# Prologue overlap distance, an early Gelu on the scalar engine, and a last-batch drain split into two halves

A Trainium2 kernel in raw Bass, reviewed for correctness before it was run.

## The reference

~~~python
import numpy as np
import jax
import jax.numpy as jnp
def _softmax(x, axis=-1):
    return jax.nn.softmax(x, axis=axis)
def _gelu(x):
    return jax.nn.gelu(x, approximate=True)
def _silu(x):
    return jax.nn.silu(x)
def _sigmoid(x):
    return jax.nn.sigmoid(x)
def _layernorm(x, axis=-1, eps=1e-05):
    m = jnp.mean(x, axis=axis, keepdims=True)
    v = jnp.var(x, axis=axis, keepdims=True)
    return (x - m) / jnp.sqrt(v + eps)
def _scatter_add(tgt, idx, src, axis=0):
    return tgt.at[idx].add(src)
def _segment_sum(src, seg, n):
    return jax.ops.segment_sum(src, seg, n)
kernel_name = 'mk_lm_tower_d1_tok_ids512_r4_daef8a'
def setup_inputs(seed: int=0):
    np.random.seed(seed)
    _w = jnp.asarray
    def _rec_inputs():
        import jax
        import jax.numpy as jnp
        _rk = jax.random.key(seed)
        x = jax.random.randint(jax.random.fold_in(_rk, 1), (8, 512), 0, 24991, jnp.int32)
        return x
    x = _rec_inputs()
    def _L0_tok_setup():
        import jax, jax.numpy as jnp
        import numpy as np
        VOCAB = 25000
        HIDDEN = 128
        NUM_CLUSTERS = 64
        B, S = (8, 512)
        key = jax.random.key(seed)
        k1, k2, k3, k4, k5 = jax.random.split(key, 5)
        return {'location_ids': jax.random.randint(k1, (B, S), 0, VOCAB), 'fine_embed_w': jax.random.normal(k2, (VOCAB, HIDDEN // 2), dtype=jnp.float32), 'coarse_embed_w': jax.random.normal(k3, (NUM_CLUSTERS, HIDDEN // 2), dtype=jnp.float32), 'loc_to_cluster_w': jax.random.normal(k4, (NUM_CLUSTERS, VOCAB), dtype=jnp.float32), 'loc_to_cluster_b': jax.random.normal(k5, (NUM_CLUSTERS,), dtype=jnp.float32)}
    _L0_tok_all = _L0_tok_setup()
    _L0_tok_in = {k: v for k, v in _L0_tok_all.items() if k in ('fine_embed_w', 'coarse_embed_w', 'loc_to_cluster_w', 'loc_to_cluster_b')}
    del _L0_tok_all
    def _L0_attn_setup():
        import jax, jax.numpy as jnp
        import numpy as np
        EPS = 1.1920929e-07
        def _rms_norm(x):
            return x * jax.lax.rsqrt(jnp.mean(jnp.square(x), axis=-1, keepdims=True) + EPS)
        key = jax.random.key(seed)
        ks = jax.random.split(key, 10)
        B, T, V, C, NB = (4, 1024, 128, 128, 64)
        s = 0.02
        return {'x': jax.random.normal(ks[0], (B, T, V), dtype=jnp.float32), 'basis': jax.random.normal(ks[1], (V, 2 * NB), dtype=jnp.float32), 'q_coeffs': jax.random.normal(ks[2], (C, 2 * NB), dtype=jnp.float32) * s, 'k_coeffs': jax.random.normal(ks[3], (C, 2 * NB), dtype=jnp.float32) * s, 'v_coeffs': jax.random.normal(ks[4], (C, 2 * NB), dtype=jnp.float32) * s, 'o_coeffs': jax.random.normal(ks[5], (C, 2 * NB), dtype=jnp.float32) * s, 'decay_logit': jnp.float32(3.0), 'mem_out_scale': jnp.float32(0.1), 'read_coeffs': jax.random.normal(ks[6], (C, 2 * NB), dtype=jnp.float32) * s, 'write_coeffs': jax.random.normal(ks[7], (C, 2 * NB), dtype=jnp.float32) * s, 'channel_mix': jax.random.normal(ks[8], (C, C), dtype=jnp.float32) * s, 'bias': jnp.zeros((C,), dtype=jnp.float32), 'op_out_scale': jnp.float32(0.1), 'mem_scale': jnp.ones((1,), dtype=jnp.float32), 'op_scale': jnp.ones((1,), dtype=jnp.float32)}
    _L0_attn_all = _L0_attn_setup()
    _L0_attn_in = {k: v for k, v in _L0_attn_all.items() if k in ('basis', 'q_coeffs', 'k_coeffs', 'v_coeffs', 'o_coeffs', 'decay_logit', 'mem_out_scale', 'read_coeffs', 'write_coeffs', 'channel_mix', 'bias', 'op_out_scale', 'mem_scale', 'op_scale')}
    del _L0_attn_all
    def _L0_ffn_setup():
        import jax, jax.numpy as jnp
        import numpy as np
        TOP_K = 6
        CAP_FACTOR = 2.0
        key = jax.random.key(seed)
        ks = jax.random.split(key, 9)
        B, S, D, F, E, SH = (4, 512, 128, 64, 64, 2)
        return {'x': jax.random.normal(ks[0], (B, S, D), jnp.float32), 'router_w': jax.random.normal(ks[1], (E, D), jnp.float32) * 0.02, 'bias': jnp.zeros((E,), jnp.float32), 'shared_w_gate': jax.random.normal(ks[2], (SH, F, D), jnp.float32) * 0.02, 'shared_w_up': jax.random.normal(ks[3], (SH, F, D), jnp.float32) * 0.02, 'shared_w_down': jax.random.normal(ks[4], (SH, D, F), jnp.float32) * 0.02, 'w_gate': jax.random.normal(ks[5], (E, F, D), jnp.float32) * 0.02, 'w_up': jax.random.normal(ks[6], (E, F, D), jnp.float32) * 0.02, 'w_down': jax.random.normal(ks[7], (E, D, F), jnp.float32) * 0.02}
    _L0_ffn_all = _L0_ffn_setup()
    _L0_ffn_in = {k: v for k, v in _L0_ffn_all.items() if k in ('router_w', 'bias', 'shared_w_gate', 'shared_w_up', 'shared_w_down', 'w_gate', 'w_up', 'w_down')}
    del _L0_ffn_all
    return {'x': x, 'L0_tok_fine_embed_w': _L0_tok_in['fine_embed_w'], 'L0_tok_coarse_embed_w': _L0_tok_in['coarse_embed_w'], 'L0_tok_loc_to_cluster_w': _L0_tok_in['loc_to_cluster_w'], 'L0_tok_loc_to_cluster_b': _L0_tok_in['loc_to_cluster_b'], 'L0_attn_basis': _L0_attn_in['basis'], 'L0_attn_q_coeffs': _L0_attn_in['q_coeffs'], 'L0_attn_k_coeffs': _L0_attn_in['k_coeffs'], 'L0_attn_v_coeffs': _L0_attn_in['v_coeffs'], 'L0_attn_o_coeffs': _L0_attn_in['o_coeffs'], 'L0_attn_decay_logit': _L0_attn_in['decay_logit'], 'L0_attn_mem_out_scale': _L0_attn_in['mem_out_scale'], 'L0_attn_read_coeffs': _L0_attn_in['read_coeffs'], 'L0_attn_write_coeffs': _L0_attn_in['write_coeffs'], 'L0_attn_channel_mix': _L0_attn_in['channel_mix'], 'L0_attn_bias': _L0_attn_in['bias'], 'L0_attn_op_out_scale': _L0_attn_in['op_out_scale'], 'L0_attn_mem_scale': _L0_attn_in['mem_scale'], 'L0_attn_op_scale': _L0_attn_in['op_scale'], 'L0_ffn_router_w': _L0_ffn_in['router_w'], 'L0_ffn_bias': _L0_ffn_in['bias'], 'L0_ffn_shared_w_gate': _L0_ffn_in['shared_w_gate'], 'L0_ffn_shared_w_up': _L0_ffn_in['shared_w_up'], 'L0_ffn_shared_w_down': _L0_ffn_in['shared_w_down'], 'L0_ffn_w_gate': _L0_ffn_in['w_gate'], 'L0_ffn_w_up': _L0_ffn_in['w_up'], 'L0_ffn_w_down': _L0_ffn_in['w_down']}
def reference(x, L0_tok_fine_embed_w, L0_tok_coarse_embed_w, L0_tok_loc_to_cluster_w, L0_tok_loc_to_cluster_b, L0_attn_basis, L0_attn_q_coeffs, L0_attn_k_coeffs, L0_attn_v_coeffs, L0_attn_o_coeffs, L0_attn_decay_logit, L0_attn_mem_out_scale, L0_attn_read_coeffs, L0_attn_write_coeffs, L0_attn_channel_mix, L0_attn_bias, L0_attn_op_out_scale, L0_attn_mem_scale, L0_attn_op_scale, L0_ffn_router_w, L0_ffn_bias, L0_ffn_shared_w_gate, L0_ffn_shared_w_up, L0_ffn_shared_w_down, L0_ffn_w_gate, L0_ffn_w_up, L0_ffn_w_down):
    import jax
    import jax.numpy as jnp
    def _L0_tok_ref(location_ids, fine_embed_w, coarse_embed_w, loc_to_cluster_w, loc_to_cluster_b):
        import jax, jax.numpy as jnp
        import numpy as np
        VOCAB = 25000
        HIDDEN = 128
        NUM_CLUSTERS = 64
        B, S = (8, 512)
        fine_emb = fine_embed_w[location_ids]
        cluster_logits = loc_to_cluster_w.T[location_ids] + loc_to_cluster_b
        cluster_dist = jax.nn.softmax(cluster_logits, axis=-1)
        coarse_emb = jnp.einsum('bsc,ch->bsh', cluster_dist, coarse_embed_w)
        return jnp.concatenate([fine_emb, coarse_emb], axis=-1)
    def _L0_attn_ref(x, basis, q_coeffs, k_coeffs, v_coeffs, o_coeffs, decay_logit, mem_out_scale, read_coeffs, write_coeffs, channel_mix, bias, op_out_scale, mem_scale, op_scale):
        import jax, jax.numpy as jnp
        import numpy as np
        EPS = 1.1920929e-07
        def _rms_norm(x):
            return x * jax.lax.rsqrt(jnp.mean(jnp.square(x), axis=-1, keepdims=True) + EPS)
        B, T, V = x.shape
        dt = x.dtype
        xn = _rms_norm(x)
        q_w = basis @ q_coeffs.T
        k_w = basis @ k_coeffs.T
        v_w = basis @ v_coeffs.T
        o_w = basis @ o_coeffs.T
        q = xn @ q_w
        k = xn @ k_w
        v = xn @ v_w
        scores = jnp.einsum('btc,bsc->bts', q, k)
        decay = jax.nn.sigmoid(decay_logit)
        pos = jnp.arange(T)
        diff = pos[None, :] - pos[:, None]
        expn = jnp.maximum(diff - 1, 0).astype(dt)
        decay_w = jnp.power(decay.astype(dt), expn) * (diff > 0).astype(dt)
        retrieved = jnp.einsum('bts,bsc->btc', scores * decay_w[None], v)
        mem_out = retrieved @ o_w.T * mem_out_scale.astype(dt)
        x = x + mem_scale.astype(dt) * mem_out
        xn2 = _rms_norm(x)
        read_w = jax.nn.softmax(basis @ read_coeffs.T, axis=0).astype(dt)
        vals = xn2 @ read_w @ channel_mix.astype(dt) + bias.astype(dt)
        vals = jax.nn.gelu(vals, approximate=False)
        write_w = (basis @ write_coeffs.T).astype(dt)
        op_out = vals @ write_w.T * op_out_scale.astype(dt)
        return x + op_scale.astype(dt) * op_out
    def _L0_ffn_ref(x, router_w, bias, shared_w_gate, shared_w_up, shared_w_down, w_gate, w_up, w_down):
        import jax, jax.numpy as jnp
        import numpy as np
        TOP_K = 6
        CAP_FACTOR = 2.0
        B, S, D = x.shape
        E = router_w.shape[0]
        K = TOP_K
        N = B * S
        C = max(1, int(N * K * CAP_FACTOR / E))
        router_logits = jnp.einsum('bsd,ed->bse', x, router_w) + bias
        hg = jnp.einsum('bsd,efd->bsef', x, shared_w_gate)
        hu = jnp.einsum('bsd,efd->bsef', x, shared_w_up)
        shared_out = jnp.einsum('bsef,edf->bsd', jax.nn.silu(hg) * hu, shared_w_down)
        shared_out = shared_out / shared_w_gate.shape[0]
        router_probs = jax.nn.softmax(router_logits, axis=-1)
        topk_p, topk_i = jax.lax.top_k(router_probs, K)
        topk_p = topk_p / (jnp.sum(topk_p, axis=-1, keepdims=True) + 1e-09)
        x_flat = x.reshape(N, D)
        flat_e = topk_i.reshape(-1)
        flat_g = topk_p.reshape(-1)
        token_ids = jnp.repeat(jnp.arange(N), K)
        order = jnp.argsort(flat_e)
        se = flat_e[order]
        st = token_ids[order]
        sg = flat_g[order]
        M = se.shape[0]
        pos = jnp.arange(M)
        is_first = jnp.concatenate([jnp.ones((1,), bool), se[1:] != se[:-1]])
        group_starts = jax.lax.cummax(pos * is_first.astype(pos.dtype))
        slot = pos - group_starts
        valid = slot < C
        safe_slot = jnp.where(valid, slot, C)
        expert_in = jnp.zeros((E, C + 1, D), x.dtype).at[se, safe_slot].set(x_flat[st])
        expert_gate = jnp.zeros((E, C + 1), x.dtype).at[se, safe_slot].set(sg)
        expert_tok = jnp.full((E, C + 1), N, jnp.int32).at[se, safe_slot].set(st.astype(jnp.int32))
        expert_mask = jnp.zeros((E, C + 1), bool).at[se, safe_slot].set(valid)
        expert_in = expert_in[:, :C]
        expert_gate = expert_gate[:, :C]
        expert_tok = expert_tok[:, :C]
        expert_mask = expert_mask[:, :C]
        hg = jnp.einsum('ecd,efd->ecf', expert_in, w_gate)
        hu = jnp.einsum('ecd,efd->ecf', expert_in, w_up)
        expert_out = jnp.einsum('ecf,edf->ecd', jax.nn.silu(hg) * hu, w_down)
        fm = expert_mask.reshape(-1)
        dst = jnp.where(fm, expert_tok.reshape(-1), N)
        fg = jnp.where(fm, expert_gate.reshape(-1), jnp.zeros((), x.dtype))
        sparse = jax.ops.segment_sum(fg[:, None] * expert_out.reshape(-1, D), dst, num_segments=N + 1)[:N]
        return shared_out + sparse.reshape(B, S, D)
    h = _L0_tok_ref(x, L0_tok_fine_embed_w, L0_tok_coarse_embed_w, L0_tok_loc_to_cluster_w, L0_tok_loc_to_cluster_b)
    h = h + _L0_attn_ref(_layernorm(h, axis=-1), L0_attn_basis, L0_attn_q_coeffs, L0_attn_k_coeffs, L0_attn_v_coeffs, L0_attn_o_coeffs, L0_attn_decay_logit, L0_attn_mem_out_scale, L0_attn_read_coeffs, L0_attn_write_coeffs, L0_attn_channel_mix, L0_attn_bias, L0_attn_op_out_scale, L0_attn_mem_scale, L0_attn_op_scale)
    h = h + _L0_ffn_ref(_layernorm(h, axis=-1), L0_ffn_router_w, L0_ffn_bias, L0_ffn_shared_w_gate, L0_ffn_shared_w_up, L0_ffn_shared_w_down, L0_ffn_w_gate, L0_ffn_w_up, L0_ffn_w_down)
    return h
_drawn_inputs = setup_inputs
def setup_inputs(seed=0):
    import zlib
    import numpy as np
    out = dict(_drawn_inputs(seed))
    spreads = {'L0_attn_bias': (0.0, 2.0), 'L0_ffn_bias': (0.0, 2.0)}
    factors = {'L0_attn_read_coeffs': 64.0,
     'L0_attn_write_coeffs': 64.0,
     'L0_attn_channel_mix': 64.0,
     'L0_ffn_router_w': 64.0,
     'L0_ffn_shared_w_gate': 55.229,
     'L0_ffn_shared_w_up': 49.945,
     'L0_ffn_shared_w_down': 49.42,
     'L0_ffn_w_gate': 64.0,
     'L0_ffn_w_up': 64.0,
     'L0_ffn_w_down': 64.0}
    for name, (base, spread) in spreads.items():
        noise = np.random.default_rng([zlib.crc32(name.encode()), seed]).standard_normal(out[name].shape)
        drawn = base * np.exp(spread * noise) if base else spread * noise
        out[name] = jnp.asarray(drawn.astype(out[name].dtype))
    for name, factor in factors.items():
        out[name] = (out[name] * factor).astype(out[name].dtype)
    return out
~~~

## The kernel before

This version passed the check below.

Parts that the change does not touch are left out, as marked.

~~~python
from contextlib import ExitStack
import concourse.bass as bass
from concourse import mybir
F32 = mybir.dt.float32
F32R = mybir.dt.float32r
I32 = mybir.dt.int32
ALU = mybir.AluOpType
ACT = mybir.ActivationFunctionType
AX = mybir.AxisListType
P = 128
BATCHES, SEQ = 8, 512
TILES = SEQ // P
HALF = 64
CLUSTERS = 64
D = 128
C = 128
EXPERTS, F, TOP = 64, 64, 6
SHARED = 2
CAPACITY = int(BATCHES * SEQ * TOP * 2.0 / EXPERTS)
ROUTED_PAIRS = EXPERTS // 2
PAIRS = ROUTED_PAIRS + SHARED // 2
RMS_EPS, LN_EPS, GATE_EPS = 1.1920929e-07, 1e-05, 1e-09
SENTINEL = 2.0
RING = 6
GATE_RING = 4
LAG = 4
SPLIT_LAG, SPLIT_RING = 2, 2
SPLITS = PAIRS // 2
DOWN_HI_AT, DOWN_LO_AT = 10, PAIRS + 1
GATHER_AT = (1, 2, 3, 4)
DVE_AT = dict(xn=0, xn_lo=2, x1=5, xn_dec=5, y_lo=4, scores=6, state=6, x2=8, result=10, logits=9, xn2=11, exp_sum=12,
              h=15, bn1=16, h2=17, bn3=17, mv1=18, x3=19, x3_lo=21, router=24, prob=26, top=27, chosen=28, gates=29,
              taken=31)
PE_AT = dict(xn_t=1, y=3, z_scores=5, state=6, mem=7, out=8, exp_t=11, xn2_t=12, vals=13, coarse=14, op=16, x3_t=20,
             router=23, gates_t=30)
ACT_AT = dict(xn_hi=2, y_hi=4, z=6, ffn_t=5, squares=9, squares2=10, cluster_exp=10, exp_t=12, xn2_t=13, vals=14,
              x3_hi=21, router_exp=24)
POOL_AT = dict(inv2=10, hx=12, inv3=18, inv1=20)
STORE_AT = 14
SQUARES = ("basis", "q", "k", "v", "o", "read", "write", "mix")
PREP = ("qk_in", "vo_in", "qk_t", "vo_t", "read_e", "read_s", "ones", "above", "mask_t", "powers_t", "to_end")
CHUNK = 11
CHUNKS = (("gate", 0, "hid0", None, -20, 3),
          ("up", 0, "rows", None, -20, 10),
          ("gate", CHUNK, "hid1", None, 3, 14),
          ("up", CHUNK, "later", None, 5, 14),
          ("gate", 2 * CHUNK, "own0", None, 5, PAIRS + 6),
          ("up", 2 * CHUNK, "own1", None, 7, PAIRS + 9))
CHUNK_OF = {(n, p0): k for k, (n, p0, *_) in enumerate(CHUNKS)}
SHIFT = 3
AHEAD = 2
def build(nc, ids, table, coarse_w, square_w, small_cols, small_rows, gate_t, up_t, down_t, out):
    ctx = ExitStack()
    with ctx:
        def sb(name, shape, dt=F32):
            return ctx.enter_context(nc.sbuf_tensor(name, shape, dt))
        sems = {}
        def sem(name):
            if name not in sems:
                sems[name] = ctx.enter_context(nc.semaphore(name))
            return sems[name]
        idx = sb("idx", [P, BATCHES * TILES], I32)
        rows = sb("rows", [P, CLUSTERS + EXPERTS + 5])
        cluster_b_row = rows[:, 0:CLUSTERS]
        router_b_row = rows[:, CLUSTERS:CLUSTERS + EXPERTS]
        scalars = rows[:, CLUSTERS + EXPERTS:]
        coarse_sb = sb("coarse_sb", [CLUSTERS, HALF])
        cols = sb("cols", [P, EXPERTS + 1])
        router_w = cols[:, 0:EXPERTS]
        bias_col = cols[:, EXPERTS:]
        shared = sb("shared", [P, (len(SQUARES) + len(PREP)) * P])
        squares = shared[:, 0:len(SQUARES) * P]
        small_w = {n: squares[:, k * P:k * P + P] for k, n in enumerate(SQUARES)}
        basis = small_w["basis"]
        (qk_in, vo_in, qk_t, vo_t, read_e, read_s,
         ones,
         above,
         mask_t,
         powers_t,
         to_end
         ) = (shared[:, k * P:k * P + P] for k in range(len(SQUARES), len(SQUARES) + len(PREP)))
        x2, x2_sq, hx, scores = (shared[:, k * SEQ:k * SEQ + SEQ].rearrange("p (t d) -> p t d", t=TILES)
                                 for k in range(4))
        xn_dec = shared[:, 4 * SEQ:4 * SEQ + (TILES - 1) * P].rearrange("p (t d) -> p t d", t=TILES - 1)
        w_hi = {n: sb(f"{n}_hi", [P, PAIRS, P], F32R) for n in ("gate", "up")}
        w_lo = {n: sb(f"{n}_lo", [P, PAIRS, P], F32R) for n in ("gate", "up")}
        w_down = sb("w_down", [P, PAIRS, P])
        down_hi = sb("down_hi", [P, SPLITS, P], F32R)
        down_lo = sb("down_lo", [P, SPLITS, P], F32R)
        ident = sb("ident", [P, P])
        decay_full = sb("decay_full", [P, P])
        decay_mask = sb("decay_mask", [P, P])
        decay_out = sb("decay_out", [P, P])
        decay_cols = sb("decay_cols", [P, 2])
        sig = sb("sig", [P, 1])
        mem_mul = sb("mem_mul", [P, 1])
        op_mul = sb("op_mul", [P, 1])
        neg_half = sb("neg_half", [P, 2 * TILES])
        ones_row = sb("ones_row", [EXPERTS, SEQ])
        qk_hi = sb("qk_hi", [P, P], F32R)
        qk_lo = sb("qk_lo", [P, P], F32R)
        vo_y_hi = sb("vo_y_hi", [P, (1 + TILES) * P], F32R)
        vo_y_lo = sb("vo_y_lo", [P, (1 + TILES) * P], F32R)
        read_stat = sb("read_stat", [P, 4])
        read_mix = sb("read_mix", [P, P])
        write_w = sb("write_w", [P, P])
        emb = [sb(f"emb{i}", [P, TILES, D]) for i in range(2)]
        lg = sb("lg", [P, TILES, CLUSTERS])
        soft = sb("soft", [P, 3, TILES])
        bn1 = sb("bn1", [P, TILES, 6])
        mv1 = sb("mv1", [P, TILES, 2])
        var1 = sb("var1", [P, 2, TILES])
        inv1 = sb("inv1", [P, 2, TILES])
        x1 = sb("x1", [P, TILES, D])
        xn = sb("xn", [P, TILES, D])
        xn2_t = sb("xn2_t", [P, SEQ])
        vals = sb("vals", [P, SEQ])
        turns = sb("turns", [P, 2 * (TILES - 1) * P])
        y_dec, state = (turns[:, k * (TILES - 1) * P:(k + 1) * (TILES - 1) * P]
                        .rearrange("p (t d) -> p t d", t=TILES - 1) for k in range(2))
# ... lines 121 to 125 left out
        xn2 = xn
        later = sb("later", [P, 3, SEQ])
        ffn_t = later[:, 0, :]
        result, h2_1 = (later[:, k, :].rearrange("p (t d) -> p t d", t=TILES) for k in (1, 2))
        h2 = [sb("h2_0", [P, TILES, D]), h2_1]
        bn3 = sb("bn3", [P, TILES, 6])
        mv3 = sb("mv3", [P, TILES, 2])
        var3 = sb("var3", [P, TILES])
        inv3 = sb("inv3", [P, TILES])
        x3, x3_t = xn, xn2_t
        x3_hi = [sb(f"x3_hi{i}", [P, SEQ], F32R) for i in range(2)]
        x3_lo = [sb(f"x3_lo{i}", [P, SEQ], F32R) for i in range(2)]
        xn_hi, xn_lo = x3_hi, x3_lo
        rl = turns[:, 0:TILES * EXPERTS].rearrange("p (t e) -> p t e", t=TILES)
# ... lines 140 to 158 left out
        gates_dram = nc.dram_tensor("gates_dram", (BATCHES, EXPERTS, SEQ), F32, kind="Internal").ap()
        def bank(name):
            return ctx.enter_context(nc.psum_tensor(name, [P, 512], F32))
# ... lines 162 to 164 left out
        bank_f = [bank(f"bank_f{i}") for i in range(2)]
        def tiles(b):
            return b[:, :].rearrange("p (t d) -> p t d", t=TILES)
        def z_scores(k):
# ... lines 169 to 205 left out
        def gate_row_loads(sp, b, r):
# ... lines 207 to 216 left out
            for k in range(2):
                sp.dma_start(gate_rows[k * F:(k + 1) * F, row, :],
                             src[k:k + 1, :].to_broadcast([F, SEQ])).then_inc(sem(f"gate_rows{row}"), 16)
        def sync_sequence(sp, b, par, late, early):
            for p in range(PAIRS):
                if p:
                    gate_row_loads(sp, b, p - 1)
                if p == STORE_AT and b:
                    store(sp, b - 1)
            if late:
                store_gates(sp, b + 1)
        def store_gates(sp, b):
            sp.wait_ge(sem("gates_t"), b + 1)
            sp.dma_start(gates_dram[b], gates_t[:, :]).then_inc(sem("gates_stored"), 16)
        def store(sp, b):
            sp.wait_ge(sem("result"), b + 1)
            sp.dma_start(out_v[b], result[:, :, :]).then_inc(sem("stored"), 16)
        @block.sync
        def _(sp):
            sp.dma_start(idx[:, :], ids).then_inc(sem("idx"), 16)
            sp.dma_start(rows[:, :], small_rows.to_broadcast([P, CLUSTERS + EXPERTS + 5])).then_inc(sem("rows"), 16)
            sp.dma_start(squares, square_w).then_inc(sem("squares"), 16)
            sp.dma_start(cols[:, :], small_cols).then_inc(sem("cols"), 16)
            sp.dma_start(coarse_sb[:, :], coarse_w).then_inc(sem("coarse_w"), 16)
            sources = {"gate": gate_t, "up": up_t}
            sp.wait_ge(sem("gathered0"), 16 * TILES)
            for k, (n, p0, buffer, before, _, _) in enumerate(CHUNKS):
                if before is not None:
                    sp.wait_ge(sem(f"split_lo{before}"), 1)
                sp.dma_start(raw[buffer], sources[n][:, p0:p0 + CHUNK, :]).then_inc(sem(f"raw{k}"), 16)
            for p0 in range(0, PAIRS, CHUNK):
                sp.dma_start(w_down[:, p0:p0 + CHUNK, :], down_t[:, p0:p0 + CHUNK, :]).then_inc(sem("w_down"), 16)
            store_gates(sp, 0)
            sequences(sp, lambda *a: sync_sequence(sp, *a))
            store(sp, BATCHES - 1)
            sp.wait_ge(sem("stored"), 16 * BATCHES + 16)
            sp.wait_ge(sem("gates_stored"), 16 * BATCHES)
        def pe_late(pe, b, par, p, early):
            f0, f1 = bank_f
            if p == PE_AT["xn_t"]:
                pe.wait_ge(sem("xn"), b + 1)
                wait(pe, "gates_t", b)
                for t in range(TILES):
                    last = pe.transpose(f0[:, t * P:t * P + P], xn[:, t, :], ident[:, :])
                last.then_inc(sem("pe_xn_t"), 1)
            if p == PE_AT["y"]:
                pe.wait_ge(sem("xn_hi"), b + 1)
                pe.wait_ge(sem("xn_lo"), b + 1)
                pe.matmul(f1[:, :], qk_hi[:, :], xn_hi[par][:, :], start=True, stop=False)
                pe.matmul(f1[:, :], qk_lo[:, :], xn_hi[par][:, :], start=False, stop=False)
                pe.matmul(f1[:, :], qk_hi[:, :], xn_lo[par][:, :], start=False, stop=True).then_inc(sem("pe_y"), 1)
            if p == PE_AT["z_scores"]:
                pe.wait_ge(sem("y_hi"), b + 1)
                pe.wait_ge(sem("y_lo"), b + 1)
                for t in range(TILES):
                    o = bank_f[t // 2][:, (t % 2) * 2 * P:(t % 2 + 1) * 2 * P]
                    c = slice(t * P, t * P + P)
                    hi, lo = (w[:, :].rearrange("p (k d) -> p k d", d=P)[:, 0:t + 2:t + 1, :] for w in (vo_y_hi, vo_y_lo))
                    pe.matmul(o, xn_hi[par][:, c], hi, start=(t % 2 == 0), stop=False, skip_group_check=True)
                    pe.matmul(o, xn_lo[par][:, c], hi, start=False, stop=False, skip_group_check=True)
# ... lines 277 to 296 left out
            if p == PE_AT["xn2_t"]:
                pe.wait_ge(sem("xn2"), b + 1)
                wait(pe, "result", b - 1)
                for t in range(TILES):
                    last = pe.transpose(f0[:, t * P:t * P + P], xn2[:, t, :], ident[:, :])
# ... lines 302 to 326 left out
            if p == PE_AT["gates_t"]:
# ... lines 328 to 331 left out
                last.then_inc(sem("pe_gates_t"), 1)
        def pe_early(pe, b, p, banks=bank_f):
            f0, f1 = banks
            if p == PE_AT["exp_t"]:
# ... lines 336 to 347 left out
        def down(pe, b, par, p):
# ... lines 349 to 353 left out
            if is_split(p):
# ... lines 355 to 360 left out
                pe.wait_ge(sem("hid_lo"), split_count(b, p))
                pe.matmul(y, down_hi[:, j, :], hid_lo[:, k, :], start=False, stop=False).then_inc(sem("down_done"), 1)
            else:
                pe.wait_ge(sem("gated"), q + 1)
                pe.matmul(y, w_down[:, p, :], hid[:, slot(par, p), :], start=(p == 0),
                          stop=(p == PAIRS - 1)).then_inc(sem("down_done"), 1)
        def gate_up(pe, b, par, p):
            q = PAIRS * b + p
# ... lines 369 to 372 left out
            for name, banks, freed in (("gate", bank_g, "silu"), ("up", bank_u, "up_used")):
# ... lines 374 to 377 left out
                pe.matmul(o, w_hi[name][:, p, :], x3_lo[par][:, :], start=False,
                          stop=True).then_inc(sem("pe_" + name), 1)
        def pe_out(pe, b):
            pe.wait_ge(sem("ffn_t"), b + 1)
            for t in range(TILES):
                last = pe.transpose(bank_f[0][:, t * P:t * P + P], ffn_t[:, t * P:t * P + P], ident[:, :])
            last.then_inc(sem("pe_out"), 1)
        def pe_sequence(pe, b, par, late, early):
            first = b == 0
# ... lines 387 to 400 left out
        def _(pe):
            f0, f1 = bank_f
            pe.wait_ge(sem("squares"), 16)
            pe.matmul(f0[:, 0:P], small_w["q"][:, :], small_w["k"][:, :], start=True, stop=True)
# ... lines 405 to 408 left out
            pe.matmul(f0[:, 3 * P:4 * P], small_w["write"][:, :], basis[:, :], start=True, stop=True,
                      skip_group_check=True).then_inc(sem("pe_prep"), 1)
            pe.wait_ge(sem("ident"), 2)
            pe.wait_ge(sem("powers"), 3)
            pe.transpose(bank_g[0][:, 0:P], mask_t[:, :], ident[:, :])
            pe.matmul(bank_g[0][:, P:2 * P], to_end[:, :], ident[:, :], start=True, stop=True, skip_group_check=True)
            pe.matmul(bank_g[0][:, 2 * P:2 * P + 1], powers_t[:, :], ident[:, 0:1], start=True, stop=True,
                      skip_group_check=True).then_inc(sem("pe_powers"), 1)
            pe.wait_ge(sem("prep1"), 1)
            pe.matmul(f1[:, 0:P], qk_in[:, :], basis[:, :], start=True, stop=True)
            pe.matmul(f1[:, P:2 * P], vo_in[:, :], basis[:, :], start=True, stop=True,
                      skip_group_check=True).then_inc(sem("pe_prep"), 1)
            pe.wait_ge(sem("coarse_w"), 16)
            for p in range(PAIRS):
                pe_early(pe, 0, p, bank_y)
            pe.wait_ge(sem("prep2"), 1)
            pe.matmul(f0[:, 0:P], qk_t[:, :], basis[:, :], start=True, stop=True, skip_group_check=True)
            pe.matmul(f0[:, P:2 * P], vo_t[:, :], basis[:, :], start=True, stop=True, skip_group_check=True)
            pe.matmul(f0[:, 2 * P:3 * P], read_s[:, :], small_w["mix"][:, :], start=True, stop=True,
                      skip_group_check=True).then_inc(sem("pe_prep"), 1)
            pe.wait_ge(sem("prep3"), 1)
            pe.wait_ge(sem("cols"), 16)
            for p in range(PAIRS):
                if p == PE_AT["gates_t"]:
                    pe.wait_ge(sem("x3_hi"), 1)
                    pe.wait_ge(sem("x3_lo"), 1)
                    for k in range(AHEAD):
                        gate_up(pe, 0, 0, k)
                pe_late(pe, 0, 0, p, False)
                pe_early(pe, 1, p - SHIFT, bank_y)
            sequences(pe, lambda *a: pe_sequence(pe, *a))
            last = BATCHES - 1
            for p in range(PAIRS - LAG, PAIRS):
                down(pe, last, 1, p)
            pe_out(pe, last)
        def act_late(act, b, par, p):
            f0, f1 = bank_f
            if p == ACT_AT["xn_hi"]:
                act.wait_ge(sem("pe_xn_t"), b + 1)
                act.activation(xn_hi[par][:, :], f0[:, :], ACT.Copy).then_inc(sem("xn_hi"), 1)
            if p == ACT_AT["y_hi"]:
                act.wait_ge(sem("pe_y"), b + 1)
                act.activation(vo_y_hi[:, P:], f1[:, :], ACT.Copy).then_inc(sem("y_hi"), 1)
            if p == ACT_AT["z"]:
                act.wait_ge(sem("pe_z_scores"), b + 1)
                for k in range(2):
                    act.activation(z[:, 2 * k:2 * k + 2, :], z_scores(k)[:, :, 0, :], ACT.Copy).then_inc(sem("z"), 1)
            if p in (ACT_AT["squares"], ACT_AT["squares2"]):
                first = 0 if p == ACT_AT["squares"] else TILES // 2
                act.wait_ge(sem("x2"), b + 1)
                for t in range(first, first + TILES // 2):
                    act.activation(x2_sq[:, t, :], x2[:, t, :], ACT.Square,
                                   accum_out=ss2[:, t:t + 1]).then_inc(sem("x2_squares"), 1)
            if p == ACT_AT["xn2_t"]:
                act.wait_ge(sem("pe_xn2_t"), b + 1)
                act.activation(xn2_t[:, :], f0[:, :], ACT.Copy).then_inc(sem("xn2_t"), 1)
            if p == ACT_AT["vals"]:
                act.wait_ge(sem("pe_vals"), b + 1)
                act.activation(vals[:, :], f1[:, :], ACT.Gelu, bias=bias_col[:, 0:1]).then_inc(sem("vals"), 1)
            if p == ACT_AT["x3_hi"]:
                act.wait_ge(sem("pe_x3_t"), b + 1)
                act.activation(x3_t[:, :], f1[:, :], ACT.Copy).then_inc(sem("x3_t"), 1)
                act.activation(x3_hi[par][:, :], f1[:, :], ACT.Copy).then_inc(sem("x3_hi"), 1)
            if p == ACT_AT["router_exp"]:
                act.wait_ge(sem("router_logits"), b + 1)
                act.activation(rl[:, :, :], rl[:, :, :], ACT.Exp).then_inc(sem("router_exp"), 1)
        def act_early(act, b, p, banks=bank_f):
            if p == ACT_AT["cluster_exp"]:
                act.wait_ge(sem("cluster_logits"), b + 1)
                act.activation(lg[:, :, :], lg[:, :, :], ACT.Exp).then_inc(sem("cluster_exp"), 1)
            if p == ACT_AT["exp_t"]:
                act.wait_ge(sem("pe_exp_t"), b + 1)
                act.activation(lge_t, banks[1][0:CLUSTERS, :], ACT.Copy).then_inc(sem("exp_t"), 1)
        def act_silu(act, b, par, p):
            q = PAIRS * b + p
            act.wait_ge(sem("pe_gate"), q + 1)
            if b == 0 and p in (0, RING // 2):
                staging_free(act, "hid1" if p else "hid0")
            wait(act, "down_done", q - RING + 1)
            act.activation(hid[:, slot(par, p), :], bank_g[(p + par) % 2][:, :], ACT.Silu).then_inc(sem("silu"), 1)
        def act_hi(act, b, par, p):
            q = PAIRS * b + p
            act.wait_ge(sem("gated"), q + 1)
            wait(act, "down_done", q - 2 * SPLIT_RING + 1)
            act.activation(hid_hi[:, (p // 2) % SPLIT_RING, :], hid[:, slot(par, p), :], ACT.Copy)\
               .then_inc(sem("hid_hi"), 1)
        def act_copy_out(act, b, par):
            act.wait_ge(sem("down_done"), PAIRS * b + PAIRS)
            act.activation(ffn_t, bank_y[par][:, :], ACT.Copy).then_inc(sem("ffn_t"), 1)
        def act_sequence(act, b, par, late, early):
            first = b == 0
            for p in range(PAIRS):
                if p == ACT_AT["ffn_t"] and not first:
                    act_copy_out(act, b - 1, 1 - par)
                if late:
                    act_late(act, b + 1, 1 - par, p)
# ... lines 505 to 511 left out
                elif not first and p < SPLIT_LAG and is_split(p - SPLIT_LAG + PAIRS):
                    act_hi(act, b - 1, 1 - par, p - SPLIT_LAG + PAIRS)
        def split_hi(act, at):
            for k, (n, p0, buffer, _, hi_at, _) in enumerate(CHUNKS):
                if hi_at == at:
                    act.wait_ge(sem(f"raw{k}"), 16)
                    act.activation(w_hi[n][:, p0:p0 + CHUNK, :], raw[buffer], ACT.Copy).then_inc(sem(f"split_hi{k}"), 1)
        @block.scalar
        def _(act):
            act.wait_ge(sem("rows"), 16)
            act.activation(sig[:, :], scalars[:, 0:1], ACT.Sigmoid).then_inc(sem("sigmoid"), 1)
            act.wait_ge(sem("read_shifted"), 1)
            act.activation(read_e[:, :], read_s[:, :], ACT.Exp, accum_out=read_stat[:, 1:2])\
               .then_inc(sem("read_exp"), 1)
            for p in range(PAIRS):
                act_early(act, 0, p, bank_y)
                split_hi(act, p - PAIRS)
            for p in range(PAIRS):
                act_late(act, 0, 0, p)
                act_early(act, 1, p - SHIFT, bank_y)
                split_hi(act, p)
                if p == DOWN_HI_AT:
                    act.wait_ge(sem("w_down"), 16 * (PAIRS // CHUNK))
                    act.activation(down_hi[:, :, :], odd_pairs(w_down), ACT.Copy).then_inc(sem("down_hi"), 1)
            sequences(act, lambda *a: act_sequence(act, *a))
            last = BATCHES - 1
            for p in range(PAIRS - SPLIT_LAG, PAIRS):
                if is_split(p):
                    act_hi(act, last, 1, p)
            act_copy_out(act, last, 1)
        def dve_late(dve, b, par, p):
            f0, f1 = bank_f
            if p == DVE_AT["xn"]:
                dve.wait_ge(sem("inv1"), b + 1)
                for t in range(TILES):
                    last = dve.tensor_scalar(xn[:, t, :], emb[par][:, t, :], mv1[:, t, 0:1], inv1[:, 1, t:t + 1],
                                             ALU.subtract, ALU.mult)
                last.then_inc(sem("xn"), 1)
            if p == DVE_AT["x1"]:
                for t in range(TILES):
                    last = dve.tensor_scalar(x1[:, t, :], emb[par][:, t, :], mv1[:, t, 0:1], inv1[:, 0, t:t + 1],
                                             ALU.subtract, ALU.mult)
                last.then_inc(sem("x1"), 1)
            if p == DVE_AT["xn_dec"]:
                dve.wait_ge(sem("xn"), b + 1)
                dve.tensor_scalar(xn_dec[:, :, :], xn[:, 1:TILES, :], decay_cols[:, 0:1], None, ALU.mult)\
                   .then_inc(sem("xn_dec"), 1)
            if p == DVE_AT["xn_lo"]:
                dve.wait_ge(sem("xn_hi"), b + 1)
                dve.tensor_tensor(xn_lo[par][:, :], f0[:, :], xn_hi[par][:, :].bitcast(F32), ALU.subtract)\
                   .then_inc(sem("xn_lo"), 1)
            if p == DVE_AT["y_lo"]:
                dve.wait_ge(sem("y_hi"), b + 1)
                dve.tensor_tensor(vo_y_lo[:, P:], f1[:, :], vo_y_hi[:, P:].bitcast(F32), ALU.subtract)
# ... lines 566 to 594 left out
            if p == DVE_AT["h2"]:
                dve.wait_ge(sem("pe_op"), b + 1)
                dve.wait_ge(sem("hx"), b + 1)
                dve.scalar_tensor_tensor(h2[par][:, :, :], tiles(f0), op_mul[:, 0:1], hx[:, :, :], ALU.mult, ALU.add)\
                   .then_inc(sem("h2"), 1)
            if p == DVE_AT["bn3"]:
                dve.wait_ge(sem("h2"), b + 1)
                for t in range(TILES):
                    dve.bn_stats(bn3[:, t, :], h2[par][:, t, :]).then_inc(sem("bn3"), 1)
                dve.wait_ge(sem("bn3"), TILES * b + TILES)
                alone(dve, "dve_passed")
# ... lines 606 to 608 left out
                dve.wait_ge(sem("mv3"), b + 1)
                dve.tensor_scalar(var3[:, :], mv3[:, :, 1], LN_EPS, None, ALU.add).then_inc(sem("var3"), 1)
            if p == DVE_AT["x3"]:
                dve.wait_ge(sem("inv3"), b + 1)
# ... lines 613 to 630 left out
            if p == DVE_AT["prob"]:
                dve.wait_ge(sem("router_exp"), b + 1)
                dve.tensor_reduce(rstat[:, 1, :], rl[:, :, :], AX.X, ALU.add).then_inc(sem("re_sum"), 1)
                dve.wait_ge(sem("re_sum"), b + 1)
                dve.reciprocal(rstat[:, 2, :], rstat[:, 1, :]).then_inc(sem("re_inv"), 1)
# ... lines 636 to 638 left out
            if p == DVE_AT["top"]:
# ... lines 640 to 643 left out
                dve.wait_ge(sem("top8"), TILES * b + TILES)
                dve.tensor_reduce(tstat[:, 0, :], top8[:, :, 2:], AX.X, ALU.add).then_inc(sem("top_sum"), 1)
                dve.wait_ge(sem("top_sum"), b + 1)
                dve.tensor_scalar(tstat[:, 1, :], tstat[:, 0, :], GATE_EPS, None, ALU.add).then_inc(sem("top_eps"), 1)
            if p == DVE_AT["chosen"]:
                for t in range(TILES):
# ... lines 650 to 662 left out
            if p == DVE_AT["taken"]:
                first = b == 0
                if not first:
                    dve.wait_ge(sem("taken"), b)
                    dve.tensor_copy(taken_end[:, :], taken[:, SEQ - 1:SEQ]).then_inc(sem("taken_end"), 1)
                    dve.wait_ge(sem("taken_end"), b)
                dve.wait_ge(sem("pe_gates_t"), b + 1)
# ... lines 670 to 674 left out
                dve.scalar_tensor_tensor(gates_t[:, :], taken[:, :], float(CAPACITY), f1[EXPERTS:, :],
                                         ALU.is_le, ALU.mult).then_inc(sem("gates_t"), 1)
        def dve_early(dve, b, par, p, use, banks=bank_f):
            e = emb[par]
            if p == DVE_AT["logits"]:
                dve.wait_ge(sem(f"gathered{par}"), 16 * TILES * use)
                dve.tensor_tensor(lg[:, :, :], e[:, :, HALF:D],
                                  cluster_b_row[:, :].unsqueeze(1).to_broadcast([P, TILES, CLUSTERS]),
                                  ALU.add).then_inc(sem("lg"), 1)
                dve.wait_ge(sem("lg"), b + 1)
                dve.tensor_reduce(soft[:, 0, :], lg[:, :, :], AX.X, ALU.max).then_inc(sem("lg_max"), 1)
# ... lines 686 to 688 left out
            if p == DVE_AT["exp_sum"]:
                dve.wait_ge(sem("cluster_exp"), b + 1)
                dve.tensor_reduce(soft[:, 1, :], lg[:, :, :], AX.X, ALU.add).then_inc(sem("lg_sum"), 1)
                dve.wait_ge(sem("lg_sum"), b + 1)
                dve.reciprocal(soft[:, 2, :], soft[:, 1, :]).then_inc(sem("lg_inv"), 1)
# ... lines 694 to 719 left out
        def dve_lo(dve, b, par, p):
            k = (p // 2) % SPLIT_RING
            dve.wait_ge(sem("hid_hi"), split_count(b, p))
            dve.tensor_tensor(hid_lo[:, k, :], hid[:, slot(par, p), :], hid_hi[:, k, :].bitcast(F32), ALU.subtract)\
               .then_inc(sem("hid_lo"), 1)
        def dve_out(dve, b, par):
            dve.wait_ge(sem("pe_out"), b + 1)
            dve.wait_ge(sem("stored"), 16 * b + 16)
            dve.tensor_tensor(result[:, :, :], tiles(bank_f[0]), h2[par][:, :, :], ALU.add).then_inc(sem("result"), 1)
        def dve_sequence(dve, b, par, late, early):
            first = b == 0
# ... lines 731 to 745 left out
        def _(dve):
# ... lines 747 to 749 left out
            dve.memset(prob[:, :, 0:2], SENTINEL).then_inc(sem("sentinel"), 1)
            dve.wait_ge(sem("sigmoid"), 1)
            dve.wait_ge(sem("ones"), 2)
            dve.tensor_scalar(decay_full[:, :], ones[:, :], sig[:, 0:1], None, ALU.mult).then_inc(sem("decay_full"), 1)
            dve.wait_ge(sem("decay_full"), 1)
            dve.wait_ge(sem("above"), 2)
            dve.wait_ge(sem("ident"), 2)
            dve.tensor_tensor_scan(mask_t[:, :], decay_full[:, :], above[:, :], 0.0, ALU.mult, ALU.add)\
                .then_inc(sem("powers"), 1)
# ... lines 759 to 762 left out
            dve.wait_ge(sem("pe_prep"), 1)
            dve.tensor_reduce(read_stat[:, 0:1], bank_f[0][:, 2 * P:3 * P], AX.X, ALU.max).then_inc(sem("read_max"), 1)
            dve.tensor_copy(qk_in[:, :], bank_f[0][:, 0:P])
            dve.tensor_copy(vo_in[:, :], bank_f[0][:, P:2 * P])
            dve.tensor_copy(write_w[:, :], bank_f[0][:, 3 * P:4 * P]).then_inc(sem("prep1"), 1)
            dve.wait_ge(sem("read_max"), 1)
            dve.tensor_scalar(read_s[:, :], bank_f[0][:, 2 * P:3 * P], read_stat[:, 0:1], None, ALU.subtract)\
               .then_inc(sem("read_shifted"), 1)
            for p in range(PAIRS):
                dve_early(dve, 0, 0, p, 1, bank_y)
                if p == DVE_AT["logits"]:
                    dve.wait_ge(sem("pe_prep"), 2)
                    dve.tensor_copy(qk_t[:, :], bank_f[1][:, 0:P])
                    dve.tensor_copy(vo_t[:, :], bank_f[1][:, P:2 * P])
                    dve.wait_ge(sem("read_exp"), 1)
                    dve.reciprocal(read_stat[:, 2:3], read_stat[:, 1:2]).then_inc(sem("read_inv"), 1)
                    dve.wait_ge(sem("read_inv"), 1)
                    dve.tensor_scalar(read_s[:, :], read_e[:, :], read_stat[:, 2:3], None, ALU.mult).then_inc(sem("prep2"), 1)
                if p == DVE_AT["mv1"]:
                    dve.wait_ge(sem("pe_prep"), 3)
                    dve.tensor_copy(qk_hi[:, :], bank_f[0][:, 0:P])
                    dve.tensor_copy(vo_y_hi[:, 0:P], bank_f[0][:, P:2 * P]).then_inc(sem("weights_hi"), 1)
                    dve.wait_ge(sem("weights_hi"), 1)
                    dve.tensor_tensor(qk_lo[:, :], bank_f[0][:, 0:P], qk_hi[:, :].bitcast(F32), ALU.subtract)
                    dve.tensor_tensor(vo_y_lo[:, 0:P], bank_f[0][:, P:2 * P], vo_y_hi[:, 0:P].bitcast(F32), ALU.subtract)
                    dve.tensor_copy(read_mix[:, :], bank_f[0][:, 2 * P:3 * P]).then_inc(sem("prep3"), 1)
                    dve.wait_ge(sem("rows"), 16)
                    dve.tensor_tensor(mem_mul[:, :], scalars[:, 1:2], scalars[:, 3:4], ALU.mult).then_inc(sem("muls"), 1)
                    dve.tensor_tensor(op_mul[:, :], scalars[:, 2:3], scalars[:, 4:5], ALU.mult).then_inc(sem("muls"), 1)
                    dve.wait_ge(sem("sentinel"), 1)
                    dve.wait_ge(sem("muls"), 2)
                    dve.wait_ge(sem("pe_powers"), 1)
                    dve.tensor_copy(decay_mask[:, :], bank_g[0][:, 0:P])
                    dve.tensor_copy(decay_out[:, :], bank_g[0][:, P:2 * P]).then_inc(sem("decays"), 1)
                    dve.tensor_copy(decay_cols[:, 0:1], bank_g[0][:, 2 * P:2 * P + 1]).then_inc(sem("decays"), 1)
                    dve.wait_ge(sem("decays"), 2)
                    dve.tensor_tensor(decay_cols[:, 1:2], decay_out[:, 0:1], decay_full[:, 0:1], ALU.mult)\
                        .then_inc(sem("decays"), 1)
            dve.wait_ge(sem("decays"), 3)
            for p in range(PAIRS):
                dve_late(dve, 0, 0, p)
                dve_early(dve, 1, 1, p - SHIFT, 1, bank_y)
                split_lo(dve, p)
            sequences(dve, lambda *a: dve_sequence(dve, *a))
            last = BATCHES - 1
            for p in range(PAIRS - SPLIT_LAG, PAIRS):
                if is_split(p):
                    dve_lo(dve, last, 1, p)
            dve_out(dve, last, 1)
        def gather(pool, b, par, t):
            at = idx[:, b * TILES + t:b * TILES + t + 1]
            if t == 0:
                wait(pool, "hx", b - 1)
                alone(pool, "pool_passed")
            pool.indirect_dma_start(emb[par][:, t, :], None, table[:, :],
                                    bass.IndirectOffsetOnAxis(ap=at, axis=0)).then_inc(sem(f"gathered{par}"), 16)
        def pool_late(pool, b, par, p):
            if p == POOL_AT["inv2"]:
                pool.wait_ge(sem("x2_squares"), TILES * b + TILES)
                alone(pool, "pool_passed")
                pool.tensor_scalar(ms2[:, :], ss2[:, :], 1.0 / D, RMS_EPS, ALU.mult, ALU.add).then_inc(sem("ms2"), 1)
                pool.wait_ge(sem("ms2"), b + 1)
                pool.tensor_tensor(inv2[:, :], ms2[:, :], neg_half[:, 0:TILES], ALU.pow).then_inc(sem("inv2"), 1)
            if p == POOL_AT["hx"]:
                pool.wait_ge(sem("x2"), b + 1)
                pool.tensor_tensor(hx[:, :, :], emb[par][:, :, :], x2[:, :, :], ALU.add).then_inc(sem("hx"), 1)
            if p == POOL_AT["inv3"]:
                pool.wait_ge(sem("var3"), b + 1)
                pool.tensor_tensor(inv3[:, :], var3[:, :], neg_half[:, 0:TILES], ALU.pow).then_inc(sem("inv3"), 1)
        def pool_early(pool, b, p):
            if p == POOL_AT["inv1"]:
                pool.wait_ge(sem("var1"), b + 1)
                pool.tensor_tensor(inv1[:, :, :], var1[:, :, :], neg_half[:, :].rearrange("p (k t) -> p k t", k=2),
# ... lines 836 to 857 left out
        def _(pool):
            pool.memset(ident[:, :], 0.0).then_inc(sem("ident"), 1)
            pool.wait_ge(sem("ident"), 1)
            pool.affine_select(out=ident[:, :], in_=ident[:, :], compare_op=ALU.not_equal, fill=1.0,
                               base=0, pattern=[[-1, P]], channel_multiplier=1).then_inc(sem("ident"), 1)
            pool.memset(neg_half[:, :], -0.5).then_inc(sem("halves"), 1)
            pool.memset(above[:, :], 0.0).then_inc(sem("above"), 1)
# ... lines 865 to 879 left out
def kernel(x, L0_tok_fine_embed_w, L0_tok_coarse_embed_w, L0_tok_loc_to_cluster_w, L0_tok_loc_to_cluster_b,
# ... lines 881 to 914 left out
    for name, v in laid_out.items():
        v = np.ascontiguousarray(v)
        arrays[name + "_dram"] = v
        args.append(nc.dram_tensor(name + "_dram", v.shape, mybir.dt.from_np(v.dtype), kind="ExternalInput").ap())
    args.append(nc.dram_tensor("out_dram", (BATCHES, SEQ, D), F32, kind="ExternalOutput").ap())
# ... lines 920 to 922 left out
~~~

## The change

The change shortens the two ends of the schedule. In the prologue, batch 1's early stages run six slots behind batch 0's late stages instead of three, and a one-column Gelu brings the activation table in before the real one needs it. In the epilogue, the last batch's output leaves in two halves. The scalar and vector engines each copy half of the down-projection bank, the tensor engine transposes each half into its own bank, and the vector engine adds and the sync engine stores half by half.

~~~diff
--- before.py
+++ after.py
@@ -46,9 +46,9 @@
           ("up", CHUNK, "later", None, 5, 14),
           ("gate", 2 * CHUNK, "own0", None, 5, PAIRS + 6),
           ("up", 2 * CHUNK, "own1", None, 7, PAIRS + 9))
 CHUNK_OF = {(n, p0): k for k, (n, p0, *_) in enumerate(CHUNKS)}
-SHIFT = 3
+SHIFT = 6
 AHEAD = 2
 def build(nc, ids, table, coarse_w, square_w, small_cols, small_rows, gate_t, up_t, down_t, out):
     ctx = ExitStack()
     with ctx:
@@ -92,8 +92,9 @@
         decay_mask = sb("decay_mask", [P, P])
         decay_out = sb("decay_out", [P, P])
         decay_cols = sb("decay_cols", [P, 2])
         sig = sb("sig", [P, 1])
+        gelu_sig = sb("gelu_sig", [P, 1])
         mem_mul = sb("mem_mul", [P, 1])
         op_mul = sb("op_mul", [P, 1])
         neg_half = sb("neg_half", [P, 2 * TILES])
         ones_row = sb("ones_row", [EXPERTS, SEQ])
@@ -247,10 +248,13 @@
             for p0 in range(0, PAIRS, CHUNK):
                 sp.dma_start(w_down[:, p0:p0 + CHUNK, :], down_t[:, p0:p0 + CHUNK, :]).then_inc(sem("w_down"), 16)
             store_gates(sp, 0)
             sequences(sp, lambda *a: sync_sequence(sp, *a))
-            store(sp, BATCHES - 1)
-            sp.wait_ge(sem("stored"), 16 * BATCHES + 16)
+            for k in range(2):
+                sp.wait_ge(sem("result_half"), k + 1)
+                sp.dma_start(out_v[BATCHES - 1][:, 2 * k:2 * k + 2, :], result[:, 2 * k:2 * k + 2, :])\
+                  .then_inc(sem("stored"), 16)
+            sp.wait_ge(sem("stored"), 16 * (BATCHES + 1) + 16)
             sp.wait_ge(sem("gates_stored"), 16 * BATCHES)
         def pe_late(pe, b, par, p, early):
             f0, f1 = bank_f
             if p == PE_AT["xn_t"]:
@@ -439,9 +443,13 @@
             sequences(pe, lambda *a: pe_sequence(pe, *a))
             last = BATCHES - 1
             for p in range(PAIRS - LAG, PAIRS):
                 down(pe, last, 1, p)
-            pe_out(pe, last)
+            for k in range(2):
+                pe.wait_ge(sem(f"ffn_half{k}"), 1)
+                for t in (2 * k, 2 * k + 1):
+                    done = pe.transpose(bank_f[k][:, t * P:t * P + P], ffn_t[:, t * P:t * P + P], ident[:, :])
+                done.then_inc(sem("out_half"), 1)
         def act_late(act, b, par, p):
             f0, f1 = bank_f
             if p == ACT_AT["xn_hi"]:
                 act.wait_ge(sem("pe_xn_t"), b + 1)
@@ -532,14 +540,17 @@
                 split_hi(act, p)
                 if p == DOWN_HI_AT:
                     act.wait_ge(sem("w_down"), 16 * (PAIRS // CHUNK))
                     act.activation(down_hi[:, :, :], odd_pairs(w_down), ACT.Copy).then_inc(sem("down_hi"), 1)
+                    act.wait_ge(sem("sigmoid"), 1)
+                    act.activation(gelu_sig[:, :], sig[:, :], ACT.Gelu)
             sequences(act, lambda *a: act_sequence(act, *a))
             last = BATCHES - 1
             for p in range(PAIRS - SPLIT_LAG, PAIRS):
                 if is_split(p):
                     act_hi(act, last, 1, p)
-            act_copy_out(act, last, 1)
+            act.wait_ge(sem("down_done"), PAIRS * BATCHES)
+            act.activation(ffn_t[:, 0:SEQ // 2], bank_y[1][:, 0:SEQ // 2], ACT.Copy).then_inc(sem("ffn_half0"), 1)
         def dve_late(dve, b, par, p):
             f0, f1 = bank_f
             if p == DVE_AT["xn"]:
                 dve.wait_ge(sem("inv1"), b + 1)
@@ -807,9 +818,15 @@
             last = BATCHES - 1
             for p in range(PAIRS - SPLIT_LAG, PAIRS):
                 if is_split(p):
                     dve_lo(dve, last, 1, p)
-            dve_out(dve, last, 1)
+            dve.wait_ge(sem("down_done"), PAIRS * BATCHES)
+            dve.tensor_copy(ffn_t[:, SEQ // 2:], bank_y[1][:, SEQ // 2:]).then_inc(sem("ffn_half1"), 1)
+            dve.wait_ge(sem("stored"), 16 * BATCHES)
+            for k in range(2):
+                dve.wait_ge(sem("out_half"), k + 1)
+                dve.tensor_tensor(result[:, 2 * k:2 * k + 2, :], tiles(bank_f[k])[:, 2 * k:2 * k + 2, :],
+                                  h2[1][:, 2 * k:2 * k + 2, :], ALU.add).then_inc(sem("result_half"), 1)
         def gather(pool, b, par, t):
             at = idx[:, b * TILES + t:b * TILES + t + 1]
             if t == 0:
                 wait(pool, "hx", b - 1)
~~~

## The check

The check is the build for the chip, then a run in the instruction-level simulator with its race detector on. The run must end, and the outputs must be finite and agree with the reference within bounds. The ways it can end:

A. it passes
B. a data race: two accesses to the same memory (SBUF, PSUM or DRAM) that nothing orders, a PSUM bank conflict among them
C. a semaphore race: a wait that different increments can meet, or an increment or clear that is not ordered with a wait and can change what the wait sees
D. deadlock or hang: instructions wait on each other for ever, whether the build finds the cycle, the simulator stops, or the run times out
E. NaN or inf turns up in an output or on the way
F. wrong values: finite, but they differ from the reference by more than the check allows
G. a read of memory that was never written or still holds another tile's data, or an access out of bounds
H. the build refuses the kernel: no space, an operand or instruction that the hardware rules do not allow, or a check of the builder such as low-precision accumulation
I. the chip stops the program with an error

## The review, before the run

**Prologue shift.** Batch 1's early stages now run at slot p − 6.
- The last stage shown is Pool `inv1` at 20 + 6 = 26, inside `range(PAIRS)` = 33 slots, so no stage is dropped.
- The batch 1 chain is DVE logits 15, ACT exp 16, PE exp_t 17, ACT exp_t 18, PE coarse 20, DVE h 21, bn1 22, mv1 24, Pool inv1 26. Every producer's slot is at or before its consumer's.
- - Where late and early work share a slot on one engine (20, 21, 24), the engine issues late first. No backward wait results, so there is no cycle.
- Early work in the prologue uses `bank_y` and late work uses `bank_f`, so they share no bank. The first `down` into `bank_y` waits on `gated`, which should follow DVE's prologue.
- `lge_t` is a view whose declaration is not shown. It is now live over slots 18 to 20. If it lies in `turns`, DVE h at 21 still precedes the `rl` write at 24.

**Gelu warm-up.** `act.wait_ge(sem("sigmoid"), 1)` orders the read of `sig`. `gelu_sig` is private, is never read, and holds four bytes per partition. Gelu of sigmoid(3) is finite. Exp, Sigmoid and Silu are already called without a bias.

**Tail counts.**
- `down_done` is 33 × 8 = 264 = `PAIRS * BATCHES`.
- `stored` has the existing base of 16, seven full stores (112) and two halves (32), which is 160 = `16 * (BATCHES + 1) + 16`. DVE's wait at 128 means that store 6 has landed. The half stores are issued only after that wait, so they cannot satisfy it early.
- `out_half` and `result_half` each have one producer and reach 1, then 2. `ffn_half0` and `ffn_half1` are separate semaphores with one increment each.
- `result` and `ffn_t` now stop at 7. The only visible waits for 8 were in the calls that were removed.

**Tail buffers.**
- `ffn_t`: batch 6's transposes precede the last `down` in PE order, so both half copies follow those reads. The halves are disjoint.
- `result`: the `stored` wait protects batch 6's data. Storing half 0 while DVE writes half 1 touches disjoint bytes.
- `bank_f[0]`: batch 6's `dve_out` precedes later `gated` work that PE waits for. `bank_f[1]`: DVE's last gates read precedes `ffn_half1` in DVE order.
- PE writes half 1 into `bank_f[1]` while DVE reads half 0 from `bank_f[0]`. These are different banks.
- Indices agree: t = 2k and 2k+1 land in columns 2k·128 onward of `bank_f[k]`, and `tiles(bank_f[k])[:, 2 * k:2 * k + 2, :]` reads those columns. Parity 1 is right for `bank_y` and `h2`.

**Least trusted place: the two reads of `bank_y[1]`.** ACT runs `act.activation(ffn_t[:, 0:SEQ // 2], bank_y[1][:, 0:SEQ // 2], ACT.Copy)` and DVE runs `dve.tensor_copy(ffn_t[:, SEQ // 2:], bank_y[1][:, SEQ // 2:])`. Both are released by the same `down_done` value of 264, and neither waits for the other.

The tensor is [128, 512] fp32, exactly one 2 KiB bank. Columns 0–255 and 256–511 therefore share a bank in all four quadrants. The Trainium skill's page "PSUM — Partial Sum Buffer" says two engines on one bank and quadrant collide even when both read and their columns are disjoint, and that colliding reads mostly return wrong data.

The old `act_copy_out` had a single reader. Elsewhere, the visible ACT and DVE reads of one bank are chained: `xn_lo` waits for `xn_hi`, and `y_lo` waits for `y_hi`. No such chain exists here. A detector that compares only bytes, or that ignores read pairs, would let it pass; one that follows the bank rule would stop it.

**Numerics.** Both fp32 copies are exact, and the adds are unchanged.

Chances: A 0.41, B 0.50, C 0.02, D 0.02, E 0.005, F 0.01, G 0.01, H 0.02, I 0.005.

Forecast: B

## The result

The version failed with a data race.

~~~text
PsumBankConflict: PSUM bank conflict (core 0): Activation READ(bank_y1) and the earlier DVE READ(bank_y1) both use PSUM bank 5, partitions 0-31, and nothing orders them: the earlier instruction is DVE instruction #1041 and engine Activation is only synchronized with DVE instructions through #1040. Two engines may not access one 2048-byte PSUM bank within the same 32-partition quadrant at the same time, reads included and whether or not their bytes overlap (here partitions 0-127 on DVE and 0-127 on Activation): the bank is one single-ported RAM per partition and the hardware does not arbitrate. On trn2 the NEFF runs to completion and NRT reports TRAINIUM_NC_ERROR_TYPE_PSUM_COLLISION (NRT_EXEC_COMPLETED_WITH_ERR, code 1004), a colliding read can return corrupted data and a colliding Activation or DVE write is mostly dropped; measured for every pairing of a PE write, an Activation read or write and a DVE read or write in one block, clean across quadrants and across banks. Order the two with a semaphore wait, or put them on different banks. (neuron-cc's scheduler fences such pairs, in a pass concourse does not run; Tile serializes the accesses to each PSUM bank.)
Prior Instruction I-8195 : DVE TensorCopy wait:S[down_done]>=264 out=[dt.float32@later_set+256:[[1536, 128], [1, 256]]] in=[dt.float32@bank_y1_set+256:[[512, 128], [1, 256]]]  update:S[ffn_half1]++1
Current Instruction I-6041 : ACT Activation wait:S[down_done]>=264 out=[dt.float32@later_set:[[1536, 128], [1, 256]]] in=[dt.float32@bank_y1_set:[[512, 128], [1, 256]], 0, 1, 0] func=ActivationFunctionType.Copy  update:S[ffn_half0]++1
~~~

## The repair

A later version passed the same check. Against the failing version:

~~~diff
--- before.py
+++ after.py
@@ -439,19 +439,19 @@
                     for k in range(AHEAD):
                         gate_up(pe, 0, 0, k)
                 pe_late(pe, 0, 0, p, False)
                 pe_early(pe, 1, p - SHIFT, bank_y)
             sequences(pe, lambda *a: pe_sequence(pe, *a))
             last = BATCHES - 1
             for p in range(PAIRS - LAG, PAIRS):
                 down(pe, last, 1, p)
             for k in range(2):
-                pe.wait_ge(sem(f"ffn_half{k}"), 1)
+                pe.wait_ge(sem("ffn_half"), k + 1)
                 for t in (2 * k, 2 * k + 1):
                     done = pe.transpose(bank_f[k][:, t * P:t * P + P], ffn_t[:, t * P:t * P + P], ident[:, :])
                 done.then_inc(sem("out_half"), 1)
         def act_late(act, b, par, p):
             f0, f1 = bank_f
             if p == ACT_AT["xn_hi"]:
                 act.wait_ge(sem("pe_xn_t"), b + 1)
                 act.activation(xn_hi[par][:, :], f0[:, :], ACT.Copy).then_inc(sem("xn_hi"), 1)
             if p == ACT_AT["y_hi"]:
@@ -543,19 +543,21 @@
                     act.activation(down_hi[:, :, :], odd_pairs(w_down), ACT.Copy).then_inc(sem("down_hi"), 1)
                     act.wait_ge(sem("sigmoid"), 1)
                     act.activation(gelu_sig[:, :], sig[:, :], ACT.Gelu)
             sequences(act, lambda *a: act_sequence(act, *a))
             last = BATCHES - 1
             for p in range(PAIRS - SPLIT_LAG, PAIRS):
                 if is_split(p):
                     act_hi(act, last, 1, p)
             act.wait_ge(sem("down_done"), PAIRS * BATCHES)
-            act.activation(ffn_t[:, 0:SEQ // 2], bank_y[1][:, 0:SEQ // 2], ACT.Copy).then_inc(sem("ffn_half0"), 1)
+            for k in range(2):
+                c = slice(k * SEQ // 2, (k + 1) * SEQ // 2)
+                act.activation(ffn_t[:, c], bank_y[1][:, c], ACT.Copy).then_inc(sem("ffn_half"), 1)
         def dve_late(dve, b, par, p):
             f0, f1 = bank_f
             if p == DVE_AT["xn"]:
                 dve.wait_ge(sem("inv1"), b + 1)
                 for t in range(TILES):
                     last = dve.tensor_scalar(xn[:, t, :], emb[par][:, t, :], mv1[:, t, 0:1], inv1[:, 1, t:t + 1],
                                              ALU.subtract, ALU.mult)
                 last.then_inc(sem("xn"), 1)
             if p == DVE_AT["x1"]:
@@ -813,20 +815,18 @@
             for p in range(PAIRS):
                 dve_late(dve, 0, 0, p)
                 dve_early(dve, 1, 1, p - SHIFT, 1, bank_y)
                 split_lo(dve, p)
             sequences(dve, lambda *a: dve_sequence(dve, *a))
             last = BATCHES - 1
             for p in range(PAIRS - SPLIT_LAG, PAIRS):
                 if is_split(p):
                     dve_lo(dve, last, 1, p)
-            dve.wait_ge(sem("down_done"), PAIRS * BATCHES)
-            dve.tensor_copy(ffn_t[:, SEQ // 2:], bank_y[1][:, SEQ // 2:]).then_inc(sem("ffn_half1"), 1)
             dve.wait_ge(sem("stored"), 16 * BATCHES)
             for k in range(2):
                 dve.wait_ge(sem("out_half"), k + 1)
                 dve.tensor_tensor(result[:, 2 * k:2 * k + 2, :], tiles(bank_f[k])[:, 2 * k:2 * k + 2, :],
                                   h2[1][:, 2 * k:2 * k + 2, :], ALU.add).then_inc(sem("result_half"), 1)
         def gather(pool, b, par, t):
             at = idx[:, b * TILES + t:b * TILES + t + 1]
             if t == 0:
                 wait(pool, "hx", b - 1)
~~~

## Which parts matter

Each of these was run through the same check:

- only the part of the repair at lines 448 to 448 (from `pe.wait_ge(sem(f"ffn_half{k}"), 1)`) of the failing version: failed with a data race, as before
- only the part of the repair at lines 552 to 552 (from `act.activation(ffn_t[:, 0:SEQ // 2], bank_y[1][:, 0:SEQ // 2], ACT.Cop`) of the failing version: failed with a data race, as before
- only the part of the repair at lines 822 to 823 (from `dve.wait_ge(sem("down_done"), PAIRS * BATCHES)`) of the failing version: deadlocked ("DeadlockException: Deadlock detected! / simulate(): machine quiescent with 10 timeline(s) still parked — deadlock: /   core 0 I-4624: parked on DeviceAcquire { device: Engine { engine: PE, component: WAIT_STAGE }, role: OTHER, parts: DeviceParts { mask: 65535, mode: 0 } }")
- the repair without its part at lines 448 to 448 (from `pe.wait_ge(sem(f"ffn_half{k}"), 1)`) of the failing version: deadlocked ("DeadlockException: Deadlock detected! / simulate(): machine quiescent with 15 timeline(s) still parked — deadlock: /   core 0 I-4621: parked on DeviceAcquire { device: Engine { engine: PE, component: WAIT_STAGE }, role: OTHER, parts: DeviceParts { mask: 65535, mode: 0 } }")
- the repair without its part at lines 552 to 552 (from `act.activation(ffn_t[:, 0:SEQ // 2], bank_y[1][:, 0:SEQ // 2], ACT.Cop`) of the failing version: deadlocked ("DeadlockException: Deadlock detected! / simulate(): machine quiescent with 15 timeline(s) still parked — deadlock: /   core 0 I-4621: parked on DeviceAcquire { device: Engine { engine: PE, component: WAIT_STAGE }, role: OTHER, parts: DeviceParts { mask: 65535, mode: 0 } }")
- the repair without its part at lines 822 to 823 (from `dve.wait_ge(sem("down_done"), PAIRS * BATCHES)`) of the failing version: failed with a data race, as before

## Why

The fault is a pair of reads in the new last-batch drain. On the scalar engine:

`act.activation(ffn_t[:, 0:SEQ // 2], bank_y[1][:, 0:SEQ // 2], ACT.Copy).then_inc(sem("ffn_half0"), 1)`

On the vector engine:

`dve.tensor_copy(ffn_t[:, SEQ // 2:], bank_y[1][:, SEQ // 2:]).then_inc(sem("ffn_half1"), 1)`

Each is preceded on its own engine by a wait for `down_done` at `PAIRS * BATCHES`. `PAIRS` is 32 + 1 = 33, so the value is 33 × 8 = 264, which is the `S[down_done]>=264` printed on both instructions. The last `down` of batch 7 on the tensor engine therefore releases both readers at the same time. Neither reader waits for the other: `ffn_half0` and `ffn_half1` are awaited only by the tensor engine.

The split is by column. `bank()` allocates `[P, 512]` fp32, which is 2048 bytes per partition, one whole bank. Columns 0–255 (the ACT operand at `bank_y1_set`) and 256–511 (the DVE operand at `bank_y1_set+256`) are disjoint bytes of that same bank. Both operands span partitions 0–127, so every quadrant is shared. The tool reports bank 5, partitions 0–31. The conflict rule goes by bank and quadrant, reads included, so disjoint bytes do not help.

The tool places the DVE copy at #1041 and says ACT is synchronised with DVE only through #1040. So ACT knows of DVE work up to the instruction before the copy, but not of the copy itself. That this knowledge travels through `hid_lo` or `gated`, then PE, then `down_done`, is an inference; some of those lines are left out.

The version before had one reader here, `act_copy_out`, and no such pair.

**What the repair does.** Deleting the DVE wait and `tensor_copy` takes the second engine off the bank, and this part removes the race. With this part alone, the race is no longer reported and the run deadlocks. With the repair minus this part, the race returns. It is a cure: the hazardous access no longer exists.

The other two parts keep the handshake whole. ACT now copies both halves in its own order and raises `ffn_half` to 1 and then 2. PE waits for `k + 1` on that one semaphore. Either part alone still races, because the DVE copy remains.

The deadlocks of the partial versions follow from missing increments:

- With only the DVE lines removed, the PE loop's `pe.wait_ge(sem(f"ffn_half{k}"), 1)` at k = 1 comes earlier in the code than the deleted copy. That copy was the only increment of `ffn_half1`, so nothing is left to satisfy the wait.
- Without the PE part, PE waits for `ffn_half0`, while ACT, later in the code, increments `ffn_half`.
- Without the ACT part, PE waits for `ffn_half`, while ACT increments `ffn_half0`.

In each of these, DVE then waits for `out_half` and the sync engine for `result_half`. The printed deadlock messages name a PE instruction but not its semaphore, so this assignment is read from the code.

`SHIFT = 6`, `gelu_sig`, the split transposes, `out_half`, `result_half` and the half stores have nothing to do with the fault. The repaired version keeps all of them and passes.

Keeping both readers and ordering them, for example with ACT waiting for `ffn_half1` before its copy, is not run. Nor does the evidence show how much time the drain saves or loses.

## On a chip

Probably yes. The Trainium skill's page "PSUM — Partial Sum Buffer" reports that overlapping ScalarE and VectorE reads of one bank and quadrant raised `PSUM_COLLISION` on every execute tried, disjoint columns included, with status 1004 and mostly wrong data in the colliding reads. Here one semaphore value releases both copies, so they would likely overlap and corrupt `ffn_t` and batch 7's output; this kernel was not run on a chip.

## The review in hindsight

The review was right, and the deciding step was to ask what orders the two readers of `bank_y[1]`: "Both are released by the same `down_done` value of 264, and neither waits for the other." It then sized the tensor as one 2 KiB bank and applied the rule by bank and quadrant rather than by bytes. The tool's message names the same two copies, the same wait value and the same rule.

One supporting observation was true but is no evidence about the check. The review noted that `xn_lo` waits for `xn_hi`, and `y_lo` for `y_hi`, so the visible ACT and DVE reads of a bank are chained elsewhere. Those waits are needed anyway, because `xn_lo` and `y_lo` read the data that ACT just wrote. They say nothing about whether read pairs on one bank are checked. The fault stands without that comparison, on the bank size and the missing wait.

## What to carry to other kernels

When a PSUM evacuation is split between ScalarE and VectorE to save time, check the split by bank and 32-partition quadrant, not by columns: two column halves of a bank-aligned [128, 512] fp32 tensor lie in one bank. Two engines released by the same semaphore value are unordered with each other unless something else orders them, and two reads are enough for a conflict. When a producer is moved to another engine, move its semaphore increments and the matching waits with it, since each partial repair here that removed the race ended in a deadlock.
